# A change to a kernel

A Trainium2 kernel in Tile. Each change is traced through the code before it is run; then its result is given, and at the end why.

## The inputs

From the reference program:

~~~python
kernel_name = 'mk_xattn_seq_d4_seqx_r4_b4bd35'
~~~

The reference program's inputs, by name, type and shape:

~~~text
x: float32 [4, 512, 512]
ctx_2048: float32 [4, 512, 512]
mask_Bx1xSxS2_ff0: float32 [4, 1, 512, 512]
mask_BxS2_ik0: int32 [4, 512]
L0_xattn_Wq: float32 [512, 512]
L0_xattn_bq: float32 [512]
L0_xattn_Wk: float32 [512, 128]
L0_xattn_bk: float32 [128]
L0_xattn_Wv: float32 [512, 128]
L0_xattn_bv: float32 [128]
L0_xattn_Wo: float32 [512, 512]
L0_xattn_bo: float32 [512]
L0_xattn_gamma: float32 [512]
L0_xattn_beta: float32 [512]
L1_xattn_ln1_w: float32 [512]
L1_xattn_ln1_b: float32 [512]
L1_xattn_ln2_w: float32 [512]
L1_xattn_ln2_b: float32 [512]
L1_xattn_maa_x: float32 [512]
L1_xattn_maa_w: float32 [512]
L1_xattn_maa_k: float32 [512]
L1_xattn_maa_v: float32 [512]
L1_xattn_maa_r: float32 [512]
L1_xattn_maa_g: float32 [512]
L1_xattn_maa_w1: float32 [512, 160]
L1_xattn_maa_w2: float32 [5, 32, 512]
L1_xattn_time_decay: float32 [512]
L1_xattn_decay_w1: float32 [512, 64]
L1_xattn_decay_w2: float32 [64, 512]
L1_xattn_faaaa: float32 [32, 16, 1]
L1_xattn_Wr: float32 [512, 512]
L1_xattn_Wk: float32 [512, 512]
L1_xattn_Wv: float32 [512, 512]
L1_xattn_Wg: float32 [512, 512]
L1_xattn_Wo: float32 [512, 512]
L1_xattn_gn_w: float32 [512]
L1_xattn_gn_b: float32 [512]
L1_xattn_fmaa_k: float32 [512]
L1_xattn_fmaa_r: float32 [512]
L1_xattn_fWk: float32 [512, 512]
L1_xattn_fWr: float32 [512, 512]
L1_xattn_fWv: float32 [512, 512]
L2_xattn_ln1_w: float32 [512]
L2_xattn_ln1_b: float32 [512]
L2_xattn_ln2_w: float32 [512]
L2_xattn_ln2_b: float32 [512]
L2_xattn_maa_x: float32 [512]
L2_xattn_maa_w1: float32 [512, 160]
L2_xattn_maa_w2: float32 [5, 32, 512]
L2_xattn_maa_stack: float32 [5, 512]
L2_xattn_time_decay: float32 [512]
L2_xattn_decay_w1: float32 [512, 64]
L2_xattn_decay_w2: float32 [64, 512]
L2_xattn_faaaa: float32 [32, 16]
L2_xattn_Wr: float32 [512, 512]
L2_xattn_Wk: float32 [512, 512]
L2_xattn_Wv: float32 [512, 512]
L2_xattn_Wg: float32 [512, 512]
L2_xattn_Wo: float32 [512, 512]
L2_xattn_gn_w: float32 [512]
L2_xattn_gn_b: float32 [512]
L2_xattn_ffn_maa_k: float32 [512]
L2_xattn_ffn_maa_r: float32 [512]
L2_xattn_ffn_Wk: float32 [512, 512]
L2_xattn_ffn_Wr: float32 [512, 512]
L2_xattn_ffn_Wv: float32 [512, 512]
L3_xattn_q_w: float32 [512, 512]
L3_xattn_q_b: float32 [512]
L3_xattn_kv_w: float32 [512, 1024]
L3_xattn_kv_b: float32 [1024]
L3_xattn_out_w: float32 [512, 512]
L3_xattn_out_b: float32 [512]
L3_xattn_postnorm_w: float32 [512]
L3_xattn_mlp_w1: float32 [512, 2048]
L3_xattn_mlp_b1: float32 [2048]
L3_xattn_mlp_w2: float32 [2048, 512]
L3_xattn_mlp_b2: float32 [512]
~~~

## The kernel

This version passes the check below. Parts that the changes do not touch are left out, as marked.

~~~python
from contextlib import ExitStack
import concourse.bass as bass
import concourse.tile as tile
from concourse import mybir
from concourse._compat import with_exitstack
from concourse.masks import make_identity
F32 = mybir.dt.float32
I32 = mybir.dt.int32
AF = mybir.ActivationFunctionType
ALU = mybir.AluOpType
AX = mybir.AxisListType
PSUM = bass.MemoryType.PSUM
P = 128
B, L, C = 4, 512, 512
KC = C // P
LT = L // P
HS = 16
TS = 256
BUFS = {"mix": 4, "cx": 3}
NW = 4
NVEC = 15
(V_MAAX, V_MAA, V_DECAY, V_LN1W, V_LN1B, V_GNW, V_GNB, V_LN2W, V_LN2B, V_FK, V_FR) = (
# ... lines 23 to 25 left out
def tile_xattn_rwkv_perceiver(ctx: ExitStack, tc: tile.TileContext, t: dict, out: bass.AP):
    nc = tc.nc
    const = ctx.enter_context(tc.tile_pool(name="const", bufs=1))
    xpool = ctx.enter_context(tc.tile_pool(name="xres", bufs=1))
    wpool = ctx.enter_context(tc.tile_pool(name="w", bufs=NW))
    ident = const.tile([P, P], F32, name="ident")
    make_identity(nc, ident)
    mhalf = const.tile([P, TS // 4], F32, name="mhalf")
    nc.gpsimd.memset(mhalf, -0.5)
    def group_mask(n, name):
        g = P // n
        m = const.tile([P, n], F32, name=name)
        nc.gpsimd.memset(m, 1.0)
        nc.gpsimd.affine_select(
            out=m, in_=m, compare_op=ALU.is_ge, fill=0.0, base=0, pattern=[[-g, n]], channel_multiplier=1
        )
        nc.gpsimd.affine_select(
            out=m, in_=m, compare_op=ALU.is_ge, fill=0.0, base=g - 1, pattern=[[g, n]], channel_multiplier=-1
        )
        return m
    mask16 = group_mask(8, "mask16")
    xn = [[xpool.tile([P, C], F32, name=f"x_{b}_{lt}") for lt in range(LT)] for b in range(B)]
    def load_w(src, name):
        w = wpool.tile([P, KC, C], F32, tag="w", name=name)
        nc.sync.dma_start(w, src.rearrange("(k p) n -> p k n", p=P))
        return w
    def row_bcast(pool, src, n, name):
        r = pool.tile([P, n], F32, name=name)
        nc.sync.dma_start(r, src[None, :].to_broadcast([P, n]))
        return r
    def mm(ps, pairs):
        for i, (lhsT, rhs) in enumerate(pairs):
            nc.tensor.matmul(ps, lhsT, rhs, start=(i == 0), stop=(i == len(pairs) - 1))
    def inv_sqrt(pool, var, n, scale, eps, tag):
        r = pool.tile([P, n], F32, tag=tag, name=tag)
        nc.vector.tensor_scalar(r, var, scale, eps, ALU.mult, ALU.add)
        nc.gpsimd.tensor_tensor(r, r, mhalf[:, :n], ALU.pow)
        return r
    def layer_norm(pool, tiles, eps, dst):
        n = len(tiles)
        mv = pool.tile([P, n, 2], F32, tag="ln_mv", name="ln_mv")
        for i, x in enumerate(tiles):
            st = pool.tile([P, 6], F32, tag="ln_st", name="ln_st", bufs=2)
            nc.vector.bn_stats(st, x)
            nc.vector.bn_aggr(mv[:, i, :], st)
        rstd = inv_sqrt(pool, mv[:, :, 1], n, 1.0, eps, "ln_rs")
        for i, x in enumerate(tiles):
            nc.vector.tensor_scalar(dst[i], x, mv[:, i, 0:1], rstd[:, i : i + 1], ALU.subtract, ALU.mult)
    psum = {}
    def psum_tile(shape, name):
        pool, tag = psum["p"]
        return pool.tile(shape, F32, tag=tag, name=name)
    def layer0(ahead, ep):
        NG, NKV, HD = 4, 8, 16
        NR = 4
        with (
            tc.tile_pool(name="l0c", bufs=1) as cp,
            tc.tile_pool(name="l0b", bufs=2) as bp,
            tc.tile_pool(name="l0s", bufs=2) as sp,
            tc.tile_pool(name="l0ps", bufs=7, space=PSUM) as ps_s,
            tc.tile_pool(name="l0po", bufs=1, space=PSUM) as ps_o,
        ):
            wk = cp.tile([P, KC, P], F32, name="wk")
            nc.sync.dma_start(wk, t["L0_Wk"].rearrange("(k p) n -> p k n", p=P))
            bk = cp.tile([P, 1], F32, name="bk")
            nc.sync.dma_start(bk, t["L0_bk"][:, None])
            bq = cp.tile([P, NG], F32, name="bq")
# ... lines 93 to 95 left out
            pm2 = cp.tile([P, 2], F32, name="pm2")
            nc.vector.tensor_reduce(pm2, par, AX.X, ALU.add)
            bkm = cp.tile([P, 2], F32, name="bkm")
            nc.vector.tensor_scalar(bkm, pm2, bk, None, ALU.mult)
            one2 = cp.tile([P, 2], F32, name="one2")
# ... lines 101 to 105 left out
            mxs = cp.tile([P, 2, LT, P], F32, name="mxs")
            nc.gpsimd.memset(mxs, 0.0)
            st = {}
            FIRST, PIECE, TURN, SUMS, LAST = range(5)
            def halves(ps, pairs):
                for i, (lhsT, rhs) in enumerate(pairs):
                    if i == len(pairs) // 2:
                        yield 1, PIECE
                    nc.tensor.matmul(ps, lhsT, rhs, start=(i == 0), stop=(i == len(pairs) - 1))
            def loads(b):
                nonlocal wq, wv, bv
                d = st[b] = {"q": [None] * NG, "nm": [None] * LT, "nmT": [None] * LT, "o2": None}
                cT = d["cT"] = wpool.tile([P, KC, L], F32, tag="w", name="cT")
# ... lines 119 to 122 left out
                xT = d["xT"] = wpool.tile([P, KC, L], F32, tag="w", name="xT")
                nc.sync.dma_start(xT, t["xT"][:, b * L : (b + 1) * L].rearrange("(k p) n -> p k n", p=P))
                if wv is None:
                    wv = cp.tile([P, KC, P], F32, name="wv")
# ... lines 127 to 129 left out
            def mask(b, lt):
                nm = st[b]["nm"][lt] = bp.tile([P, L], F32, tag="nm", name="nm", bufs=5)
                nc.sync.dma_start(nm, t["mask0"][b, 0, lt * P : (lt + 1) * P, :])
            def residual(b):
                nonlocal wo, bo, gamma, beta
                if wo is None:
                    wo = load_w(t["L0_Wo"], "l0_wo")
                    bo = row_bcast(cp, t["L0_bo"], C, "bo")
                    gamma = row_bcast(cp, t["L0_gamma"], C, "gamma")
                    beta = row_bcast(cp, t["L0_beta"], C, "beta")
                for lt in range(LT):
                    nc.sync.dma_start(xn[b][lt], t["x"][b, lt * P : (lt + 1) * P, :])
                st[b]["rows"] = bo, gamma, beta
            def rows_again(b):
                rows = wpool.tile([P, KC, C], F32, tag="w", name="rows")
                for i, n in enumerate(("bo", "gamma", "beta")):
                    nc.sync.dma_start(rows[:, i], t["L0_" + n][None, :].to_broadcast([P, C]))
                st[b]["rows"] = rows[:, 0], rows[:, 1], rows[:, 2]
                st[b]["o3"] = sp.tile([P, LT, KC, P], F32, tag="aT", name="o3s", bufs=5)
            def keys(b):
                d = st[b]
                km = d["km"] = bp.tile([P, 2, L], F32, tag="km", name="km")
                pk = ps_s.tile([P, L], F32, tag="s", name="pk")
                yield from halves(pk, [(wk[:, k, :], d["cT"][:, k, :]) for k in range(KC)])
                for a in range(2):
                    nc.scalar.activation(
                        km[:, a, :], pk, AF.Identity, bias=bkm[:, a : a + 1], scale=pm2[:, a : a + 1]
                    )
            def vals(b):
                d = st[b]
                vp = d["vp"] = bp.tile([P, LT, NKV, 2 * HD], F32, tag="vp", name="vp")
                nc.gpsimd.memset(vp, 0.0)
                nc.gpsimd.memset(vp[:, :, :, HD : HD + 1], 1.0)
                pv = ps_s.tile([P, LT, NKV, HD], F32, tag="s", name="pv")
# ... lines 164 to 174 left out
            def query(b, g):
                d = st[b]
                q = d["q"][g] = bp.tile([P, L], F32, tag="q", name="q", bufs=3)
                pq = ps_s.tile([P, L], F32, tag="s", name="pq")
                yield from halves(pq, [(wq[:, k, g * P : (g + 1) * P], d["xT"][:, k, :]) for k in range(KC)])
                nc.scalar.activation(q, pq, AF.Identity, bias=bq[:, g : g + 1], scale=0.25)
            def maskT(b, s):
                d = st[b]
                pt = ps_s.tile([P, L], F32, tag="s", name="ptm")
                for lt in range(LT):
                    nc.tensor.transpose(pt[:, lt * P : (lt + 1) * P], d["nm"][lt][:, s * P : (s + 1) * P], ident)
                nmT = d["nmT"][s] = bp.tile([P, L], F32, tag="nmT", name="nmT", bufs=5)
                nc.scalar.copy(nmT, pt)
            def scores(u):
# ... lines 189 to 191 left out
                for r in range(NR):
                    rs = slice(32 * r, 32 * r + 32)
                    psc = ps_s.tile([P, L], F32, tag="s", name="psc")
# ... lines 195 to 203 left out
                for r in range(NR):
                    sc = sp.tile([P, L], F32, tag="sc", name="sc", bufs=1)
# ... lines 206 to 209 left out
            def lowered(u):
                b, g, a, _ = u
                d = st[b]
                pt = ps_s.tile([P, LT, P], F32, tag="s", name="pmx")
                for lt in range(LT):
                    nc.tensor.transpose(pt[:, lt, :], mxs[:, a, lt, :], ident)
                q2 = d["q2", a] = sp.tile([P, L], F32, tag="q2", name="q2")
                nc.vector.tensor_tensor(q2, d["q"][g], pt.rearrange("p l q -> p (l q)"), ALU.subtract)
            def turned(u, s, aT):
                b, g, a, _ = u
                d = st[b]
                w = sp.tile([P, NR, L], F32, tag="aT", name="aT", bufs=5)
                aT.append(w)
                nmT = d["nmT"][s]
                n = NR if u == units[-1] else 1
                for r in range(NR):
                    rs = slice(32 * r, 32 * r + 32)
                    pst = ps_s.tile([P, L], F32, tag="s", name="pst")
                    nc.tensor.matmul(
                        pst,
                        d["km"][rs, a, s * P : (s + 1) * P],
                        d["q2", a][rs, :],
                        start=True,
                        stop=True,
                        tile_position=(32 * r, 0),
                    )
                    if r < n:
                        nc.vector.tensor_tensor(w[:, r, :], pst, nmT, ALU.add)
                    else:
                        nc.scalar.copy(w[:, r, :], pst)
                if n < NR:
                    nc.gpsimd.tensor_tensor(
                        w[:, n:, :], w[:, n:, :], nmT[:, None, :].to_broadcast([P, NR - n, L]), ALU.add
                    )
            def weights(s, aT):
                w = aT[s].rearrange("p r l -> p (r l)")
                nc.scalar.activation(w, w, AF.Exp)
            def values(u, aT, po, s):
                b, g, a, _ = u
                for r in range(NR):
                    nc.tensor.matmul(
                        po[32 * r : 32 * r + 32, :],
                        st[b]["vp"][:, s, 2 * r + a, :],
                        aT[s][:, r, :],
                        start=(s == 0),
                        stop=(s == LT - 1),
                        tile_position=(0, 32 * r),
                    )
            def outputs(u, po):
                b, g, a, _ = u
                d = st[b]
                o1 = sp.tile([P, L], F32, tag="o1", name="o1")
                nc.scalar.copy(o1, po)
                yield 1, PIECE
                pn = ps_s.tile([P, LT, NR, 2 * HD], F32, tag="s", name="pn")
# ... lines 265 to 269 left out
                if d["o2"] is None:
                    d["o2"] = [
                        sp.tile([P, NR, 2, NG, HD], F32, tag="o2", name="o2", bufs=2 * LT) for _ in range(LT)
                    ]
                rs = sp.tile([P, LT, NR], F32, tag="rs", name="rs")
# ... lines 275 to 282 left out
            def finish(b, lt):
# ... lines 284 to 288 left out
                pt = ps_s.tile([P, KC, P], F32, tag="s", name="pt2")
                for k in range(KC):
                    nc.tensor.transpose(pt[:, k, :], o2[:, k * P : (k + 1) * P], ident)
                y = st[b]["o3"][:, lt] if final else sp.tile([P, KC, P], F32, tag="o1", name="o3")
                nc.scalar.copy(y, pt)
                yield (1 + lt if final else 2), PIECE
                pp = ps_s.tile([P, C], F32, tag="s", name="pp")
# ... lines 296 to 304 left out
                mv = ep.tile([P, 2, 2], F32, tag="mv_mix", name="ln_mv")[:, 0]
                s6 = ep.tile([P, 6], F32, tag="ln_st", name="ln_st", bufs=4)
# ... lines 307 to 314 left out
            NU = len(units) // B
            todo = {}
            def later(i, ph, f, *args):
                todo.setdefault((i, ph), []).append(lambda: f(*args))
            def spread(i, gen):
                at = next(gen, None)
                if at:
                    later(i + at[0], at[1], spread, i + at[0], gen)
            def piece(i, f, *args):
                later(i, PIECE, lambda: spread(i, f(*args)))
            def values_of(u, aT, s, box):
                if s == 0:
                    box.append(ps_o.tile([P, L], F32, tag="o", name="po"))
                values(u, aT, box[0], s)
            def outputs_of(i, u, box):
                spread(i, outputs(u, box[0]))
# ... lines 331 to 381 left out
    def recurrent(lp, ep):
        NI = 4
        NT = TS // P
        units = [(li, b, hf) for li in (1, 2) for b in range(B) for hf in range(L // TS)]
        orders = {1: "wkvrg", 2: "kwvrg"}
        G = 2 * NI
        TP = TS // 2
        EARLY, SOON, MID, LATE = range(4)
        mp = sp = pvr = pyp = W = A = None
        k32 = group_mask(32, "k32")
        ksel = lp.tile([P, 4, 32], F32, name="ksel")
        nc.vector.tensor_copy(ksel, k32[:, None, :].to_broadcast([P, 4, 32]))
        kself = ksel.rearrange("p a h -> p (a h)")
        g32 = lp.tile([P, 32], F32, name="g32")
        nc.vector.tensor_reduce(g32, ident.rearrange("p (a h) -> p h a", a=4), AX.X, ALU.add)
        gm32 = lp.tile([P, 32], F32, name="gm32")
        nc.vector.tensor_scalar(gm32, g32, 1.0 / HS, None, ALU.mult)
        vsel = lp.tile([P, 32, 4], F32, name="vsel")
        nc.vector.tensor_copy(vsel, g32[:, :, None].to_broadcast([P, 32, 4]))
        vself = vsel.rearrange("p h a -> p (h a)")
        gsel = lp.tile([P, 4, 32], F32, name="gsel")
        nc.vector.tensor_copy(gsel, g32[:, None, :].to_broadcast([P, 4, 32]))
        gself = gsel.rearrange("p a h -> p (a h)")
        gmean = lp.tile([P, P], F32, name="gmean")
        nc.vector.tensor_scalar(gmean, gself, 1.0 / HS, None, ALU.mult)
        rp = lp.tile([P, TS], F32, name="rp")
        nc.gpsimd.memset(rp, 0.0)
        stT = lp.tile([P, KC, B, 2], F32, name="stT")
# ... lines 410 to 412 left out
        def load_small(li):
            n = f"L{li}_"
            d = small[li] = {}
            vec = d["vec"] = lp.tile([P, KC, NVEC], F32, tag="vec", name=n + "vec", bufs=2)
            nc.sync.dma_start(vec, t[n + "vec"].rearrange("(k p) v -> p k v", p=P))
            vk = d["vk"] = lp.tile([P, NI, NVEC], F32, tag="veck", name=n + "veck", bufs=2)
            nc.sync.dma_start(vk, t[n + "vec"].rearrange("(p i) v -> p i v", i=NI))
            u = d["u"] = lp.tile([P, NI], F32, tag="u", name=n + "u", bufs=2)
            nc.sync.dma_start(u, t[n + "u"].rearrange("h (a i) -> (h a) i", i=NI))
            vp = lp.tile([P, NI, NVEC], F32, tag="vecp", name=n + "vecp", bufs=1)
# ... lines 423 to 426 left out
            gn = d["gn"] = lp.tile([P, NI, 2], F32, tag="gnv", name=n + "gn", bufs=2)
            nc.vector.tensor_scalar(gn, vp[:, :, V_GNW : V_GNB + 1], 0.5, None, ALU.mult)
            w1 = d["w1"] = lp.tile([P, KC, 160], F32, tag="w1", name=n + "w1")
            nc.sync.dma_start(w1, t[n + "maa_w1"].rearrange("(k p) n -> p k n", p=P))
            w2 = d["w2"] = lp.tile([P, C], F32, tag="w2", name=n + "w2")
            nc.sync.dma_start(w2, t[n + "maa_w2"][0:4].rearrange("f d c -> (f d) c"))
            dw1 = d["dw1"] = lp.tile([P, KC, 64], F32, tag="dw1", name=n + "dw1")
            nc.sync.dma_start(dw1, t[n + "decay_w1"].rearrange("(k p) n -> p k n", p=P))
            dw2 = d["dw2"] = lp.tile([96, C], F32, tag="dw2", name=n + "dw2")
# ... lines 436 to 439 left out
        def perm(w, i):
            return w.rearrange("p (m i) -> p i m", i=NI)[:, i]
        def flat(a):
            return a.rearrange("p a l -> p (a l)")
        def pairs(a):
            return a.rearrange("p i (m o) -> p i o m", o=2)
        def firsts(a):
            return a[:, :, :TP]
        def seconds(a):
            return a[:, :, TP:]
        def stats(tag, tiles):
            mv = ep.tile([P, NT, 2], F32, tag="mv_" + tag, name="ln_mv")
            for i, x in enumerate(tiles):
                s6 = ep.tile([P, 6], F32, tag="ln_st", name="ln_st", bufs=4)
                nc.vector.bn_stats(s6, x)
                nc.vector.bn_aggr(mv[:, i, :], s6)
            nm = mv[:, :, 0]
            nc.vector.tensor_scalar(nm, nm, -1.0, None, ALU.mult)
            rstd = inv_sqrt(ep, mv[:, :, 1], NT, 1.0, 1e-5, "rs_" + tag)
            nc.gpsimd.tensor_tensor(nm, nm, rstd, ALU.mult)
            return nm, rstd
        def scaled(tag, tiles, nm, rstd):
            if mp:
                z = mp.tile([P, NT, C], F32, tag=tag, name="z", bufs=BUFS[tag])
            else:
                z = wpool.tile([P, 2, NT, C], F32, tag="w", name="z0")[:, 0]
            for i, x in enumerate(tiles):
                nc.scalar.activation(
                    z[:, i], x, AF.Identity, bias=nm[:, i : i + 1], scale=rstd[:, i : i + 1]
                )
            return z
        def turned(z, vec, xa, wi, bi):
            for k in range(0, KC, 2):
                pt = psum_tile([P, 2, NT, P], "ptn")
                for a in range(2):
                    for i in range(NT):
                        nc.tensor.transpose(pt[:, a, i, :], z[:, i, (k + a) * P : (k + a + 1) * P], ident)
                for a in range(2):
                    nc.scalar.activation(
                        xa[:, k + a],
                        pt[:, a].rearrange("p i l -> p (i l)"),
                        AF.Identity,
                        bias=vec[:, k + a, bi : bi + 1],
                        scale=vec[:, k + a, wi : wi + 1],
                    )
        def added(dst, src):
            nc.gpsimd.dma_start(dst, src, accum_op=ALU.add)
        def shift(sx, cur, before):
            nc.gpsimd.tensor_tensor(sx[:, :, 1:], cur[:, :, : TS - 1], cur[:, :, 1:], ALU.subtract)
            nc.gpsimd.tensor_tensor(sx[:, :, 0], before, cur[:, :, 0], ALU.subtract)
        st = {}
        def mixes(q):
            li, b, hf = units[q]
            n = f"L{li}_"
            if li not in small:
                load_small(li)
            c = small[li]
            vec, order = c["vec"], orders[li]
            d = st[q] = {}
            full = [P, NI, TS]
            cur = lp.tile([P, KC, TS], F32, tag="xa", name="xa")
            tiles = xn[b][hf * NT : (hf + 1) * NT]
            nm, rstd = stats("mix", tiles)
            yield -12 if q == 1 else -10, EARLY
            z = scaled("mix", tiles, nm, rstd)
            yield -11 if q == 1 else -9, EARLY
            turned(z, vec, cur, V_LN1W, V_LN1B)
            last = d["last"] = ep.tile([P, KC], F32, tag="last", name="last")
            nc.scalar.copy(last, cur[:, :, TS - 1])
            yield -11 if q == 1 else -9, MID
            if mp:
                sx = mp.tile([P, KC, TS], F32, tag="sx", name="sx", bufs=1)
            else:
                both = wpool.tile([P, 2, KC, TS], F32, tag="w", name="sx0")
                sx, mix = both[:, 0], both[:, 1]
            shift(sx, cur, stT[:, :, b, 1] if hf == 0 else st[q - 1]["last"])
            yield (-10, EARLY) if q == 1 else (-9, LATE)
            if mp:
                mix = mp.tile([P, KC, TS], F32, tag="mix", name="mixx", bufs=BUFS["mix"])
            for k in range(KC):
                nc.vector.scalar_tensor_tensor(
                    mix[:, k], sx[:, k], vec[:, k, V_MAAX : V_MAAX + 1], cur[:, k], ALU.mult, ALU.add
                )
            yield (-10, MID) if q == 1 else (-8, EARLY)
            th = lp.tile([P, 2, TS], F32, tag="th", name="th")
            pm = psum_tile([P, TS], "pm")
            mm(pm, [(c["w1"][:, k, :P], mix[:, k, :]) for k in range(KC)])
            nc.scalar.activation(th[:, 0, :], pm, AF.Tanh)
            pm = psum_tile([P, TS], "pm")
            for k in range(KC):
                nc.tensor.matmul(
                    pm[64:96],
                    c["w1"][:, k, P:],
                    mix[:, k, :],
                    start=(k == 0),
                    stop=(k == KC - 1),
                    tile_position=(0, 64),
                )
            nc.scalar.activation(th[64:96, 1, :], pm[64:96], AF.Tanh)
            ms = {}
            def second(pair):
                for x in pair:
                    ms[x] = mp.tile([P, KC, TS], F32, tag="mix", name="mix_" + x, bufs=BUFS["mix"])
                for k in range(0, KC, 2):
                    pms = {x: psum_tile([P, 2, TS], "pmm") for x in pair}
                    for a in range(2):
                        for x in pair:
                            f = order.index(x)
                            r, w = (32 * f, c["w2"]) if f < 4 else (64, c["dw2"])
                            nc.tensor.matmul(
                                pms[x][:, a, :],
                                w[r : r + 32, (k + a) * P : (k + a + 1) * P],
                                th[r : r + 32, f // 4, :],
                                start=True,
                                stop=True,
                                tile_position=(r, 0),
                            )
                    for x in pair:
                        i = V_MAA + order.index(x)
                        for a in range(2):
                            nc.scalar.activation(
                                ms[x][:, k + a, :], pms[x][:, a, :], AF.Identity, bias=vec[:, k + a, i : i + 1]
                            )
            def mixed(pair):
                for x in pair:
                    nc.vector.tensor_tensor(ms[x], ms[x], sx, ALU.mult)
                    if q:
                        added(ms[x], cur)
                    else:
                        nc.vector.tensor_tensor(ms[x], ms[x], cur, ALU.add)
            def product(x):
                dst = d[x] = mp.tile(full, F32, tag="o_" + x, name="o_" + x, bufs=1 if x == "v" else 2)
                dst4 = dst.rearrange("p i (o m) -> p i o m", o=2)
                wx = load_w(t[n + "W" + x], n + "w" + x)
                for i in range(0, NI, 2):
                    pm = psum_tile([P, 2, TS], "pm")
                    for a in range(2):
                        if x in "kr":
                            mm(pm[:, a, :], [(perm(wx[:, k], i + a), ms[x][:, k, :]) for k in range(KC)])
                            continue
                        for k in range(KC):
                            for j in range(4):
                                nc.tensor.matmul(
                                    pm[32 * j : 32 * j + 32, a, :],
                                    wx[:, k].rearrange("p (h j i) -> p j i h", j=4, i=NI)[:, j, i + a],
                                    ms[x][:, k, :],
                                    start=(k == 0),
                                    stop=(k == KC - 1),
                                    tile_position=(0, 32 * j),
                                )
                    if x == "g":
                        nc.scalar.activation(dst[:, i : i + 2, :], pm, AF.Tanh, scale=0.5)
                        gates.append((flat(dst[:, i : i + 2, :]), flat(pm)))
                        continue
                    pm4 = pairs(pm)
                    nc.scalar.copy(dst4[:, i : i + 2], pm4)
                    if x == "r":
                        for a in range(2):
                            nc.scalar.activation(
                                ruk[:, i + a, :].rearrange("p (o m) -> p o m", o=2),
                                pm4[:, a],
                                AF.Copy,
                                scale=c["u"][:, i + a : i + a + 1],
                            )
            gates = []
            def gated():
                for dst, pm in gates:
                    nc.vector.scalar_tensor_tensor(dst, dst, 1.0, pm, ALU.add, ALU.mult)
            yield (-7, EARLY) if q == 1 else (-8, LATE)
            second("wk")
            yield -7, MID if q == 1 else EARLY
            second("vr")
            yield -7, LATE
            mixed("wk")
            yield -6, LATE
            if hf == 0:
                S = d["S"] = sp.tile([P, NI, HS], F32, tag="S", name="S")
                nc.sync.dma_start(
                    S.rearrange("p s t -> p (s t)"),
                    t["ctx"][b, 2 : 2 + HS, :].rearrange("s (q f) -> (s q) f", f=NI * HS),
                )
            pm = psum_tile([P, TS], "pm")
            mm(pm[:64], [(c["dw1"][:, k], ms["w"][:, k, :]) for k in range(KC)])
            td = sp.tile([64, TS], F32, tag="td", name="td", bufs=1)
            nc.scalar.activation(td, pm[:64], AF.Tanh)
            mixed("vr")
            yield -5, EARLY
            w = d["w"] = mp.tile(full, F32, tag="o_w", name="o_w", bufs=1)
            mg = ms["g"] = mp.tile([P, KC, TS], F32, tag="mix", name="mix_g", bufs=BUFS["mix"])
            ig = V_MAA + order.index("g")
            for i in range(0, NI, 2):
                pm, pmg = psum_tile([P, 2, TS], "pm"), psum_tile([P, 2, TS], "pmm")
                for a in range(2):
                    nc.tensor.matmul(
                        pm[:, a, :], perm(c["dw2"][:64], i + a), td, start=True, stop=True, tile_position=(0, 0)
                    )
                    nc.tensor.matmul(
                        pmg[:, a, :],
                        c["dw2"][64:96, (i + a) * P : (i + a + 1) * P],
                        th[64:96, 1, :],
                        start=True,
                        stop=True,
                        tile_position=(64, 0),
                    )
                for a in range(2):
                    nc.scalar.activation(
                        w[:, i + a, :].rearrange("p (o m) -> p o m", o=2),
                        pairs(pm)[:, a],
                        AF.Exp,
                        bias=c["vk"][:, i + a, V_DECAY : V_DECAY + 1],
                    )
                for a in range(2):
                    nc.scalar.activation(mg[:, i + a, :], pmg[:, a, :], AF.Identity, bias=vec[:, i + a, ig : ig + 1])
            nc.scalar.activation(w, w, AF.Exp, scale=-1.0)
            yield -5, MID
            product("k")
            yield -4, MID
            if q > 0:
                product("v")
            else:
                ruk = mp.tile(full, F32, tag="mix", name="ruk", bufs=BUFS["mix"])
                product("r")
            yield -4, LATE
            mixed("g")
            yield -3, MID
            if q > 0:
                ruk = mp.tile(full, F32, tag="mix", name="ruk", bufs=BUFS["mix"])
                product("r")
            else:
                product("v")
                repeated(0, 0)
            yield -2, EARLY
            k, r = d["k"], d["r"]
            nc.gpsimd.tensor_tensor(ruk, ruk, k, ALU.mult)
            rk = mp.tile([P, NI, TP], F32, tag="rk", name="rk", bufs=1)
            nc.vector.tensor_tensor(rk, seconds(r), firsts(k), ALU.mult)
            D = d["D"] = mp.tile([P, NI, TP], F32, tag="D", name="D", bufs=1)
            nc.vector.tensor_tensor(D, firsts(w), seconds(w), ALU.mult)
            nc.vector.tensor_tensor(seconds(r), seconds(r), firsts(w), ALU.mult)
            if q > 0:
                yield -2, MID
                product("g")
            yield -2, LATE
            nc.vector.tensor_tensor(firsts(k), firsts(k), seconds(w), ALU.mult)
            if q > 0:
                gated()
            yield 0, EARLY
            pm = psum_tile([P, TS + TP], "al")
            mm(pm[:, :TS], [(kself, ruk[:, i, :]) for i in range(NI)])
            mm(pm[:, TS:], [(kself, rk[:, i, :]) for i in range(NI)])
            al = sp.tile([P, TS], F32, tag="al", name="al", bufs=1)
            nc.scalar.copy(al, pm[:, :TS])
            yield 0, SOON
            nc.vector.tensor_tensor(
                rk, firsts(d["v"]), pm[:, None, TS:].to_broadcast([P, NI, TP]), ALU.mult
            )
            yield 0, LATE
            y = d["y"] = mp.tile(full, F32, tag="y", name="y")
            nc.gpsimd.tensor_tensor(y, d["v"], al[:, None, :].to_broadcast(full), ALU.mult)
            nc.gpsimd.tensor_tensor(seconds(y), seconds(y), rk, ALU.add)
            if q == 0:
                product("g")
                yield 1, LATE
                gated()
        vrs = {}
        def repeated(q, e):
            vr = vrs[q, e] = pvr.tile([P, 4, 2, TS], F32, tag="vr", name="vr")
            v = st[q]["v"]
            for a in range(4):
                rs = slice(32 * a, 32 * a + 32)
                nc.tensor.matmul(
                    vr[:, a].rearrange("p f l -> p (f l)"),
                    vself[rs],
                    flat(v[rs, 2 * e : 2 * e + 2, :]),
                    start=True,
                    stop=True,
                    tile_position=(32 * a, 0),
                )
        kvs, ys = {}, {}
        def begun(g):
            q, e, i = place(g)
            d = st[q]
            if units[q][2]:
                d["S"] = st[q - 1]["S"]
            kv = kvs[g] = mp.tile([P, 8, TP + 1], F32, tag="kv", name="kv")
            for half, dst in ((seconds, kv), (firsts, A)):
                nc.vector.tensor_tensor(
                    dst[:, :, 1:],
                    half(vrs[q, e].rearrange("p q f l -> p (q f) l")),
                    half(d["k"][:, i : i + 1, :]).to_broadcast([P, 8, TP]),
                    ALU.mult,
                )
            nc.vector.tensor_copy(quarters(kv)[:, :, :, 0], states(q)[:, i, e])
            if g == 0:
                nc.vector.tensor_tensor(flat(kv), flat(kv), flat(A), ALU.add)
            else:
                added(flat(kv), flat(A))
            nc.scalar.copy(W[g % 2][:, :, 1:], d["D"][:, i : i + 1, :].to_broadcast([P, 8, TP]))
        def place(g):
            q, j = divmod(g, G)
            return q, j // NI, j % NI
        def quarters(kv):
            return kv.rearrange("p (q f) l -> p q f l", f=2)
        def states(q):
            return st[q]["S"].rearrange("p i (q e f) -> p i e q f", e=2, f=2)
        def scan(g):
            q, e, i = place(g)
            d = st[q]
            kv = kvs.pop(g)
            nc.vector.tensor_tensor_scan(flat(kv), flat(W[g % 2]), flat(kv), 0.0, ALU.mult, ALU.add)
            if units[q][2] == 0:
                nc.vector.tensor_copy(states(q)[:, i, e], quarters(kv)[:, :, :, TP])
            for h in range(2):
                y = ys[g, h] = mp.tile([P, 4, 2, TP], F32, tag="ry", name="ry", bufs=4)
                nc.vector.tensor_tensor(
                    y,
                    kv[:, 4 * h : 4 * h + 4, None, :TP].to_broadcast([P, 4, 2, TP]),
                    d["r"][:, i].rearrange("p (o m) -> p o m", o=2)[:, None].to_broadcast([P, 4, 2, TP]),
                    ALU.mult,
                )
        def summed(g):
            q, e, i = place(g)
            d = st[q]
            if i == 0:
                d["py"] = pyp.tile([P, 2, TS], F32, tag="y", name="py")
            for a in range(4):
                nc.tensor.matmul(
                    d["py"][32 * a : 32 * a + 32],
                    k32,
                    ys[g, a // 2][:, 2 * (a % 2) : 2 * (a % 2) + 2].rearrange("p v o m -> p v (o m)"),
                    start=(i == 0),
                    stop=(i == NI - 1),
                    tile_position=(0, 32 * a),
                )
            del ys[g, 0], ys[g, 1]
        def taken(g):
            q, e, i = place(g)
            ye = st[q]["y"][:, 2 * e : 2 * e + 2, :]
            nc.vector.tensor_tensor(ye, st[q]["py"], ye, ALU.add)
        def outputs(q):
            li, b, hf = units[q]
            n = f"L{li}_"
            c, d = small[li], st[q]
            y = d["y"]
            NQ = TS // 4
            full = [P, NI, TS]
            mean = sp.tile([P, TS], F32, tag="mean", name="mean", bufs=1)
            nc.gpsimd.tensor_tensor(mean, y[:, 0, :], y[:, 1, :], ALU.add)
            yield 8, LATE
            for i in range(2, NI):
                nc.gpsimd.tensor_tensor(mean, mean, y[:, i, :], ALU.add)
            yield 9, EARLY
            pm = psum_tile([P, TS], "pmean")
            mm(pm, [(gmean, mean)])
            nc.scalar.copy(mean, pm)
            yield 9, LATE
            nc.vector.tensor_tensor(y, y, mean[:, None, :].to_broadcast(full), ALU.subtract)
            yield 10, EARLY
            sq = mp.tile(full, F32, tag="cx", name="sq", bufs=BUFS["cx"])
            nc.scalar.activation(sq, y, AF.Square)
            yield 10, SOON
            var = psum_tile([P, NQ], "var")
            for i in range(NI):
                for a in range(4):
                    nc.tensor.matmul(
                        var[32 * a : 32 * a + 32],
                        gm32,
                        sq[:, i, NQ * a : NQ * a + NQ],
                        start=(i == 0),
                        stop=(i == NI - 1),
                        tile_position=(0, 32 * a),
                    )
            yield 10, LATE
            rstd = sp.tile([P, NQ], F32, tag="gn_rs", name="gn_rs")
            nc.vector.tensor_scalar(rstd, var, 1.0, 1e-5, ALU.mult, ALU.add)
            yield 11, EARLY
            nc.gpsimd.tensor_tensor(rstd, rstd, mhalf[:, :NQ], ALU.pow)
            yield 12, LATE
            for a in range(4):
                rs = slice(32 * a, 32 * a + 32)
                nc.scalar.copy(rp[rs, NQ * a : NQ * a + NQ], rstd[rs])
            yield 13, EARLY
            pm = psum_tile([P, TS], "pbc")
            mm(pm, [(gself, rp)])
            bc = sp.tile([P, TS], F32, tag="mean", name="bc", bufs=1)
            nc.scalar.copy(bc, pm)
            yield 13, LATE
            nc.vector.tensor_tensor(y, y, bc[:, None, :].to_broadcast(full), ALU.mult)
            yield 14, EARLY
            yg = mp.tile(full, F32, tag="cx", name="yg", bufs=BUFS["cx"])
            for i in range(NI):
                nc.scalar.activation(
                    yg[:, i].rearrange("p (m o) -> p o m", o=2),
                    y[:, i].rearrange("p (o m) -> p o m", o=2),
                    AF.Identity,
                    bias=c["gn"][:, i, 1:2],
                    scale=c["gn"][:, i, 0:1],
                )
            nc.gpsimd.tensor_tensor(yg, yg, d["g"], ALU.mult)
            yield 15, MID
            wo = wpool.tile([P, NI, C], F32, tag="w", name=n + "wo")
            for a in range(4):
                nc.sync.dma_start(
                    wo[32 * a : 32 * a + 32], t[n + "Wo"].rearrange("(h a i) n -> a h i n", a=4, i=NI)[a]
                )
            pms = []
            for lt in range(NT):
                pm = psum_tile([P, C], "pm")
                mm(pm, [(yg[:, i, lt * P : (lt + 1) * P], wo[:, i, :]) for i in range(NI)])
                pms.append(pm)
            yield 15, LATE
            for lt in range(NT):
                x = xn[b][hf * NT + lt]
                nc.vector.tensor_tensor(x, pms[lt], x, ALU.add)
        def channels(q):
            li, b, hf = units[q]
            n = f"L{li}_"
            vec, d = small[li]["vec"], st[q]
            xs = xn[b][hf * NT : (hf + 1) * NT]
            nm, rstd = stats("cx", xs)
            yield 21, EARLY
            z = scaled("cx", xs, nm, rstd)
            yield 22, EARLY
            cur = mp.tile([P, KC, TS], F32, tag="xc", name="xc", bufs=1)
            turned(z, vec, cur, V_LN2W, V_LN2B)
            last = d["lastc"] = sp.tile([P, KC], F32, tag="lastc", name="lastc")
            nc.scalar.copy(last, cur[:, :, TS - 1])
            yield 22, MID
            sx = mp.tile([P, KC, TS], F32, tag="sxc", name="sxc", bufs=1)
            shift(sx, cur, stT[:, :, b, 0] if hf == 0 else st[q - 1]["lastc"])
            def shifted(name, i):
                dst = mp.tile([P, KC, TS], F32, tag="cx", name=name, bufs=BUFS["cx"])
                for k in range(KC):
                    nc.scalar.activation(dst[:, k], sx[:, k], AF.Copy, scale=vec[:, k, i : i + 1])
                added(dst, cur)
                return dst
            yield 23, EARLY
            xk = shifted("xk", V_FK)
            yield 23, LATE
            xr = shifted("xr", V_FR)
            yield 24, MID
            kk = mp.tile([P, KC, TS], F32, tag="cx", name="kk", bufs=BUFS["cx"])
            fk = load_w(t[n + "fWk"], n + "fk")
            for m in range(0, KC, 2):
                pm = psum_tile([P, 2, TS], "pm")
                for a in range(2):
                    mm(pm[:, a, :], [(fk[:, k, (m + a) * P : (m + a + 1) * P], xk[:, k, :]) for k in range(KC)])
                nc.scalar.activation(kk[:, m : m + 2, :], pm, AF.Relu)
                nc.scalar.activation(kk[:, m : m + 2, :], kk[:, m : m + 2, :], AF.Square, scale=0.5**0.5)
            yield 25, MID
            fr = load_w(t[n + "fWr"], n + "fr")
            rr = flat(xr).rearrange("p (i c) -> p i c", i=NT)
            prs = []
            for lt in range(NT):
                pr = psum_tile([P, C], "pr")
                mm(pr, [(xr[:, k, lt * P : (lt + 1) * P], fr[:, k, :]) for k in range(KC)])
                prs.append(pr)
            for lt in range(NT):
                nc.scalar.activation(rr[:, lt], prs[lt], AF.Tanh, scale=0.5)
            yield 26, MID
            fv = load_w(t[n + "fWv"], n + "fv")
            pvs = []
            for lt in range(NT):
                ls = slice(lt * P, (lt + 1) * P)
                pv = psum_tile([P, C], "pv")
                mm(pv, [(kk[:, k, ls], fv[:, k, :]) for k in range(KC)])
                pvs.append(pv)
            yield 27, EARLY
            for lt in range(NT):
                nc.vector.scalar_tensor_tensor(rr[:, lt], rr[:, lt], 1.0, pvs[lt], ALU.add, ALU.mult)
            yield 27, LATE
            for lt in range(NT):
                added(xs[lt], rr[:, lt])
        first = mixes(0)
        for _ in range(6):
            at = next(first)
            yield
        steps = {}
        def follow(q, at, gen):
            g, ph = at
            steps.setdefault((G * q + g, ph), []).append((q, gen))
        follow(0, at, first)
        for q in range(len(units)):
            if q > 0:
                follow(q, (-13 if q == 1 else -11, LATE), mixes(q))
            follow(q, (6, LATE), outputs(q))
            follow(q, (19, LATE), channels(q))
        end = G * len(units)
        with (
            tc.tile_pool(name="rm", bufs=2) as mp,
            tc.tile_pool(name="rs", bufs=2) as sp,
            tc.tile_pool(name="rpv", bufs=1, space=PSUM) as pvr,
            tc.tile_pool(name="rpy", bufs=1, space=PSUM) as pyp,
            tc.tile_pool(name="rpp", bufs=3, space=PSUM) as pp,
        ):
            psum["p"] = pp, "p"
            W = [mp.tile([P, 8, TP + 1], F32, tag=f"W{i}", name=f"W{i}", bufs=1) for i in range(2)]
            A = mp.tile([P, 8, TP + 1], F32, tag="A", name="A", bufs=1)
            for z in (*W, A):
                nc.gpsimd.memset(z[:, :, 0:1], 0.0)
            for g in range(at[0], end + 28):
                if 0 < g <= end:
                    summed(g - 1)
                if -1 <= g < end - 1:
                    begun(g + 1)
                if 0 <= g < end:
                    scan(g)
                if 0 < g < end - 2 and g % NI == NI - 2:
                    repeated(*place(g + 2)[:2])
                for ph in (EARLY, SOON, MID, LATE):
                    for q, gen in steps.pop((g, ph), ()):
                        at = next(gen, None)
                        if at:
                            follow(q, at, gen)
                    if ph == MID and 0 < g <= end and g % NI == 0:
                        taken(g - 1)
    def layer3():
        NH, HD, N = 16, 32, 2 * L
        NB = N // P
        NR = 4
        T2 = 2 * P
        with (
            tc.tile_pool(name="l3c", bufs=1) as cp,
            tc.tile_pool(name="l3b", bufs=1) as bp,
            tc.tile_pool(name="l3s", bufs=2) as sp,
            tc.tile_pool(name="l3ps", bufs=7, space=PSUM) as ps_s,
            tc.tile_pool(name="l3po", bufs=1, space=PSUM) as ps_o,
        ):
            cols = cp.tile([P, KC, 3], F32, name="cols3")
            nc.sync.dma_start(cols, t["L3_cols"].rearrange("(k p) v -> p k v", p=P))
            nc.vector.tensor_scalar(cols[:, :, 0], cols[:, :, 0], -1.0 / HD, None, ALU.mult)
            vb = row_bcast(cp, t["L3_vb"], C, "vb")
            ones = cp.tile([P, 32], F32, name="ones")
            nc.gpsimd.memset(ones, 1.0)
            zeros = cp.tile([P, L], F32, name="zeros")
            nc.gpsimd.memset(zeros, 0.0)
            ob = row_bcast(cp, t["L3_ob"], C, "ob")
            b1 = cp.tile([P, 4 * KC], F32, name="b1")
            nc.sync.dma_start(b1, t["L3_b1"])
            b2 = row_bcast(cp, t["L3_b2"], C, "b2")
            st = [{} for _ in range(B)]
            def begin(b):
                d = st[b]
                cT = d["cT"] = bp.tile([P, KC, L], F32, tag="cT", name="cT")
                nc.sync.dma_start(cT, t["ctxT"][:, b * L : (b + 1) * L].rearrange("(k p) n -> p k n", p=P))
                mi = sp.tile([P, L], I32, tag="sc", name="mi")
                nc.sync.dma_start(mi, t["mask3"][b : b + 1, :].to_broadcast([P, L]))
                nm = bp.tile([P, L], F32, tag="nm", name="nm", bufs=2)
                nc.vector.tensor_scalar(nm, mi, 0.0, 1e30, ALU.is_equal, ALU.mult)
                d["nm"] = nm, zeros
                mci = bp.tile([P, LT], I32, tag="mci", name="mci", bufs=2)
                nc.sync.dma_start(mci, t["mask3"][b].rearrange("(s p) -> p s", p=P))
                mc = d["mc"] = bp.tile([P, LT], F32, tag="mc", name="mc", bufs=2)
                nc.vector.tensor_scalar(mc, mci, 0.0, -1e30, ALU.is_equal, ALU.mult)
                xT = d["xT"] = bp.tile([P, KC, L], F32, tag="xT", name="xT")
                for k in range(KC):
                    pt = ps_s.tile([P, L], F32, tag="s", name="ptx")
                    for i in range(LT):
                        nc.tensor.transpose(pt[:, i * P : (i + 1) * P], xn[b][i][:, k * P : (k + 1) * P], ident)
                    nc.scalar.copy(xT[:, k, :], pt)
                    if k % 2:
                        yield
            def prep(b, m):
                d = st[b]
                ms = slice(m * P, (m + 1) * P)
                w3 = {}
                for x in "qkv":
                    w3[x] = bp.tile([P, KC, P], F32, tag="w3" + x, name="w3" + x)
                    nc.sync.dma_start(w3[x], t["L3_W" + x][:, ms].rearrange("(k p) n -> p k n", p=P))
                q = d["q", m] = bp.tile([P, L], F32, tag="q", name="q", bufs=3)
                pm = ps_s.tile([P, L], F32, tag="s", name="pq")
                mm(pm, [(w3["q"][:, k, :], d["xT"][:, k, :]) for k in range(KC)])
                nc.scalar.activation(q, pm, AF.Identity, bias=cols[:, m, 0:1], scale=-1.0 / HD)
                yield
                kT = d["k", m] = bp.tile([P, 2, L], F32, tag="kT", name="kT", bufs=3)
                v = d["v", m] = bp.tile([P, NB, P], F32, tag="v", name="v", bufs=3)
                for a, src in enumerate((d["cT"], d["xT"])):
                    pm = ps_s.tile([P, L], F32, tag="s", name="pk")
                    mm(pm, [(w3["k"][:, k, :], src[:, k, :]) for k in range(KC)])
                    nc.scalar.activation(kT[:, a, :], pm, AF.Identity, bias=cols[:, m, 1:2])
                    yield
                    pm = ps_s.tile([P, LT, P], F32, tag="s", name="pv")
                    for j in range(LT):
                        mm(pm[:, j, :], [(src[:, k, j * P : (j + 1) * P], w3["v"][:, k, :]) for k in range(KC)])
                    nc.vector.tensor_tensor(
                        v[:, a * LT : (a + 1) * LT, :],
                        pm,
                        vb[:, None, ms].to_broadcast([P, LT, P]),
                        ALU.add,
                    )
                    yield
            def row_scores(lhsT, rhs, name):
                ps = []
                for r in range(NR):
                    rs = slice(32 * r, 32 * r + 32)
                    psc = ps_s.tile([P, L], F32, tag="s", name=name)
                    nc.tensor.matmul(psc, lhsT[rs], rhs[rs], start=True, stop=True, tile_position=(32 * r, 0))
                    ps.append(psc)
                return ps
            def least(u, lt, a):
                b, m = u
                d = st[b]
                if (lt, a) == (0, 0):
                    d["mx", m] = sp.tile([P, 2, LT, NR], F32, tag="mx", name="mx", bufs=2)
                mx = d["mx", m]
                ps = row_scores(d["q", m][:, lt * P : (lt + 1) * P], d["k", m][:, a, :], "psc")
                for r in range(NR):
                    sc = sp.tile([P, L], F32, tag="sc", name="sc", bufs=2)
                    nc.vector.tensor_tensor_reduce(
                        sc,
                        ps[r],
                        d["nm"][a],
                        1.0,
                        mx[:, 0, lt, r : r + 1] if a else 3.0e38,
                        ALU.add,
# ... lines 1055 to 1057 left out
            def spread(u):
                b, m = u
                d = st[b]
                mb = d["mb"] = sp.tile([P, NR, L], F32, tag="mb", name="mb", bufs=1)
                for r in range(NR):
                    pb = ps_s.tile([P, L], F32, tag="s", name="pb")
                    for lt in range(LT):
                        nc.tensor.transpose(
                            pb[:, lt * P : (lt + 1) * P], d["mx", m][:, 1, lt, r : r + 1].to_broadcast([P, P]), ident
                        )
                    nc.scalar.copy(mb[:, r, :], pb)
            def turned(u, s):
                b, m = u
                d = st[b]
                ps = row_scores(d["k", m][:, s // LT, s % LT * P : (s % LT + 1) * P], d["q", m], "pst")
                w = d["w", s] = sp.tile([P, NR, L], F32, tag="aT", name="aT", bufs=3)
                for r in range(NR):
                    nc.vector.tensor_tensor(w[:, r, :], ps[r], d["mb"][:, r, :], ALU.subtract)
                wf = w.rearrange("p r l -> p (r l)")
                if s < LT:
                    nc.scalar.activation(wf, wf, AF.Exp, bias=d["mc"][:, s : s + 1], scale=-1.0)
                else:
                    nc.scalar.activation(wf, wf, AF.Exp, scale=-1.0)
                if s == 1:
                    acc = d["acc", m] = sp.tile([P, NR, L], F32, tag="acc", name="acc", bufs=1)
                    nc.gpsimd.tensor_tensor(acc, d["w", 0], w, ALU.add)
                elif s > 1:
                    nc.gpsimd.tensor_tensor(d["acc", m], d["acc", m], w, ALU.add)
            def columns(po, lhsT, rhs, **kw):
                for r in range(NR):
                    nc.tensor.matmul(
                        po[32 * r : 32 * r + 32, :], lhsT(r), rhs[:, r, :], tile_position=(0, 32 * r), **kw
                    )
            def values(u, s):
                b, m = u
                d = st[b]
                if s == 0:
                    d["po"] = ps_o.tile([P, L], F32, tag="o", name="po")
# ... lines 1096 to 1099 left out
                if s == NB - 1:
                    if "y" not in d:
                        d["y"] = bp.tile([P, KC, L], F32, tag="y", name="y")
                    nc.scalar.copy(d["y"][:, m, :], d["po"])
            def counted(u):
                b, m = u
                d = st[b]
                pn = ps_s.tile([P, L], F32, tag="s", name="pn")
                columns(pn, lambda r: ones, d["acc", m], start=True, stop=True)
                rs = d["rs", m] = sp.tile([P, L], F32, tag="sc", name="rs")
                nc.vector.reciprocal(rs, pn)
            def divided(u):
                b, m = u
                d = st[b]
                y = d["y"][:, m, :]
                nc.vector.tensor_tensor(y, y, d["rs", m], ALU.mult)
            def finish(b):
# ... lines 1117 to 1120 left out
                for lt in range(LT):
                    pm = ps_s.tile([P, C], F32, tag="s", name="pout")
                    mm(pm, [(y[:, k, lt * P : (lt + 1) * P], wo[:, k, :]) for k in range(KC)])
                    x = xn[b][lt]
                    ao = sp.tile([P, C], F32, tag="ao", name="ao", bufs=4)
                    nc.vector.tensor_tensor(ao, pm, ob, ALU.add)
                    nc.vector.tensor_tensor(ao, ao, x, ALU.add)
                    sq = sp.tile([P, C], F32, tag="sc", name="sq")
                    ss = sp.tile([P, 1], F32, tag="ss", name="ss")
# ... lines 1130 to 1135 left out
                for h in range(L // T2):
                    nT = bp.tile([P, KC, T2], F32, tag="nT", name="nT", bufs=2)
                    for k in range(0, KC, 2):
                        pt = ps_s.tile([P, 2, 2, P], F32, tag="s", name="ptn")
# ... lines 1140 to 1154 left out
                for h in range(L // T2):
                    nT = nTs[h]
                    for j in range(4):
                        m1 = load_w(t["L3_W1"][:, j * C : (j + 1) * C], f"l3_m1_{j}")
                        hT = bp.tile([P, KC, T2], F32, tag="hT", name="hT", bufs=2)
                        for m in range(0, KC, 2):
                            pm = ps_s.tile([P, 2, T2], F32, tag="s", name="ph")
# ... lines 1162 to 1170 left out
                        for i in range(2):
                            lt = 2 * h + i
                            pm = ps_s.tile([P, C], F32, tag="s", name="po2")
# ... lines 1174 to 1178 left out
            def chain(*gens):
                for x in gens:
                    yield from x
            def piece(*gens):
                return any(next(x, NB) is None for x in gens)
            units = [(b, m) for b in range(B) for m in range(KC)]
            NU = NB * len(units)
            def behind(i):
                if i < NU - NB * (KC - 1) + 2:
                    return 38 * ((1 - i) % (NB * KC)) // (NB * KC)
                return sum(0.75 if j < NU - NB else 1.35 if j < NU else 2 for j in range(i + 1, NU + NB))
            LAG = 2
# ... lines 1191 to 1234 left out
    E = mybir.EngineType
    with (
        tc.manual_schedule(engines={E.PE, E.DVE, E.Activation, E.Pool}),
        tc.tile_pool(name="rl", bufs=1) as lp,
        tc.tile_pool(name="rt", bufs=2) as ep,
# ... lines 1240 to 1287 left out
def kernel(**inputs):
# ... lines 1289 to 1293 left out
    for name, a in _layout({k: np.asarray(v) for k, v in inputs.items()}).items():
        arrays[f"in_{name}"] = a
        aps[name] = nc.dram_tensor(f"in_{name}", a.shape, mybir.dt.from_np(a.dtype), kind="ExternalInput").ap()
    out = nc.dram_tensor("out", (B, L, C), F32, kind="ExternalOutput").ap()
# ... lines 1298 to 1302 left out
~~~

## The check

Each version is built for the chip and then run in the instruction-level simulator with its race detector on. The run must end, and the outputs must be finite and agree with the reference within bounds. A version can fail by a data race, a semaphore race, a deadlock, NaN or inf, wrong values, a read of memory that it has not written, or a refusal by the build. The simulator fills memory that was never written with NaN and refuses most reads of bytes that still belong to an earlier tile. Tile gives a tile its slot at its first write; tiles of one tag take their slots in the order in which the code first writes them, while other ready work may be reordered; a deadlock over slots is found when the kernel is built.

## Change 1, to the kernel above

~~~diff
--- before.py
+++ after.py
@@ -669,6 +669,8 @@
                 product("v")
                 repeated(0, 0)
             yield -2, EARLY
+            if q > 0:
+                product("g")
             k, r = d["k"], d["r"]
             nc.gpsimd.tensor_tensor(ruk, ruk, k, ALU.mult)
             rk = mp.tile([P, NI, TP], F32, tag="rk", name="rk", bufs=1)
@@ -676,10 +678,7 @@
             D = d["D"] = mp.tile([P, NI, TP], F32, tag="D", name="D", bufs=1)
             nc.vector.tensor_tensor(D, firsts(w), seconds(w), ALU.mult)
             nc.vector.tensor_tensor(seconds(r), seconds(r), firsts(w), ALU.mult)
-            if q > 0:
-                yield -2, MID
-                product("g")
-            yield -2, LATE
+            yield -2, MID
             nc.vector.tensor_tensor(firsts(k), firsts(k), seconds(w), ALU.mult)
             if q > 0:
                 gated()
@@ -859,7 +858,7 @@
             nm, rstd = stats("cx", xs)
             yield 21, EARLY
             z = scaled("cx", xs, nm, rstd)
-            yield 22, EARLY
+            yield 22, SOON
             cur = mp.tile([P, KC, TS], F32, tag="xc", name="xc", bufs=1)
             turned(z, vec, cur, V_LN2W, V_LN2B)
             last = d["lastc"] = sp.tile([P, KC], F32, tag="lastc", name="lastc")
~~~

### Trace

1. The hunks in order.
 - Hunk 1 puts `product("g")` for q > 0 directly after `yield -2, EARLY`, ahead of the `ruk`, `rk`, `D` and `seconds(r)` work. It touches tag `o_g` (bufs=2), one `w` slot, PSUM tag `p` (3 slots, two tiles) and `gates`.
 - Hunk 2 removes the old `yield -2, MID` plus `product("g")`. `yield -2, LATE` becomes `yield -2, MID`, so the `firsts(k)` multiply and `gated()` run in MID, for q = 0 as well.
 - Hunk 3 moves the `turned` of `channels` from (22, EARLY) to (22, SOON).

2. Operands of the moved product. `ms["g"]` is finished by `mixed("g")`, issued after `yield -4, LATE`, two steps earlier. `wx` is loaded inside `product`. `dst` is SBUF written by ScalarE, and `pm` is [P, 2, 256] F32, 2048 bytes, one bank. No operand is new, and the writers precede the reads in the code.

3. PSUM slots: can tag `p` jam? `gates` holds two tiles from (8q-2, EARLY) to (8q-2, MID). Between them, offsets congruent to 6 modulo 8 are mixes -10 (`scaled`, no PSUM), outputs 14 (`yg`, no PSUM) and channels 22 SOON (`turned`, two `ptn` tiles, one at a time). The third slot serves `ptn`. Even if the second `ptn` waited for a gate slot, `gated()` on DVE needs only the earlier Tanh and matmuls, and nothing ahead of it on DVE reads `ptn` or `cur` of channels. PSUM closes.

4. The `firsts(k)` multiply one phase earlier: `ruk*k` on Pool and `rk` on DVE both read the old k, and both stand before the yield. The tracked dependency on the `o_k` tile keeps the write behind them. For q = 0 the same lines hold, and `gates` is filled later, after `yield 0, LATE`. This closes.

5. SBUF tag `o_g`: `bufs=1 if x == "v" else 2` gives two slots. Who last reads the g of unit q-2? `outputs(q-2)` does, with `nc.gpsimd.tensor_tensor(yg, yg, d["g"], ALU.mult)` after `yield 14, EARLY`, which is absolute step 8(q-2)+14 = 8q-2, phase EARLY. The new `product("g")` of unit q stands in that same step and phase, so the order inside the list decides.

6. List order for q = 2, step 14. `mixes(2)` resumes at (-3, MID), absolute (13, MID), and its `yield -2, EARLY` appends it to `steps[(14, EARLY)]` then. `outputs(0)` resumes at (13, LATE) after `yield 13, LATE`, and its `yield 14, EARLY` appends it afterwards. The loop `for q, gen in steps.pop((g, ph), ())` follows append order, so `mixes(2)` runs before `outputs(0)`.

7. Slots by hand. g of unit 0 is written at (0, LATE), slot one. g of unit 1 is written at 8-2 = (6, EARLY), slot two. g of unit 2 is the third tile, first written by `nc.scalar.activation(dst[:, i : i + 2, :], pm, AF.Tanh, scale=0.5)` in (14, EARLY). A slot is needed there. Unit 0's g is still to be read by the Pool multiply in `outputs(0)`. Unit 1's g is read only at 8+14 = step 22.

8. Could ScalarE run the `outputs(0)` work first? That Pool multiply reads `yg`, which comes from four `nc.scalar.activation(... AF.Identity ...)` calls issued after the Tanh in the code. `tc.manual_schedule(engines={E.PE, E.DVE, E.Activation, E.Pool})` names Activation, so its written order stands; the Trainium skill's PSUM page also says the ScalarE queue is strict FIFO. The Tanh of unit 2 waits for the Pool read of unit 0's g, the Pool read waits for `yg`, and `yg` stands behind the Tanh. The cycle is closed and depends on no timing.

9. Was this cycle absent before? The old product stood in (14, MID), behind every EARLY entry of step 14, so `yg` and the Pool multiply of `outputs(0)` came first. The removed MID yield carried that order.

10. Middle and last trips: for q = 9, step 70, `outputs(7)` is appended from (69, LATE) and `mixes(9)` from (69, MID). For q = 15, step 118, the order is the same. Every q from 2 on has the inversion, and q = 2 meets it first.

11. Hunk 3 for completeness: `cur` tag `xc` is written in SOON and `shift` reads it in MID, still after it. `turned` lands ahead of its readers. This closes.

12. Weighing: PSUM use, k reuse and the `turned` move close. The two-slot `o_g` tag meets a third writer ahead of the last reader's producer on the same in-order engine, certain on every schedule. The forecast is a slot deadlock, found when the kernel is built.

Verdict before the run: it deadlocks (chance of passing: 4 in 100).

### Result

The version deadlocked.

~~~text
DeadlockException: Deadlock detected!
Tile L2_w1_10645 (needed by I-10646, InstDMACopy from kernel.py::430) is waiting for a slot of tag 'w1' of pool 'rl' (bufs=1); all of that tag's slots are held by L1_w1_1609.
Tile L2_w2_10647 (needed by I-10648, InstDMACopy from kernel.py::432) is waiting for a slot of tag 'w2' of pool 'rl' (bufs=1); all of that tag's slots are held by L1_w2_1611.
Tile L2_dw1_10649 (needed by I-10650, InstDMACopy from kernel.py::434) is waiting for a slot of tag 'dw1' of pool 'rl' (bufs=1); all of that tag's slots are held by L1_dw1_1613.
Tile L2_dw2_10651 (needed by I-10652, InstDMACopy from kernel.py::436) is waiting for a slot of tag 'dw2' of pool 'rl' (bufs=1); all of that tag's slots are held by L1_dw2_1615.
Tile S_9737 (needed by I-9738, InstDMACopy from kernel.py::617) is waiting for a slot of tag 'S' (without tag= or offset=, a tile's tag is its name) of pool 'rs' (bufs=2); all of that tag's slots are held by S_7215, S_8423.
Tile o_g_7467 (needed by I-7503, InstActivation from kernel.py::591) is waiting for a slot of tag 'o_g' (without tag= or offset=, a tile's tag is its name) of pool 'rm' (bufs=2); all of that tag's slots are held by o_g_6536, o_g_6937.
Tile L1_wg_8040 (needed by I-8041, InstDMACopy from kernel.py::50) is waiting for a slot of tag 'w' of pool 'w' (bufs=4); all of that tag's slots are held by L1_wk_7824, L1_wo_7589, L1_wr_7978, L1_wv_7875.
If the tiles on a line above must be live at the same time, raise bufs= for their tag or give some of them another tag.
  line 1297, in kernel: with tile.TileContext(nc) as tc:
~~~

## Trying a fix

Steps 5 to 8 found it: o_g_7467, needed by the Tanh I-7503 at line 591, waits while o_g_6536 and o_g_6937 hold both slots. Hunk 1's EARLY product set it off. The repair must issue that product after the step's EARLY `yg` work; SOON does, before MID `gated()`.

~~~diff
--- before.py
+++ after.py
@@ -670,6 +670,4 @@
                 repeated(0, 0)
             yield -2, EARLY
-            if q > 0:
-                product("g")
             k, r = d["k"], d["r"]
             nc.gpsimd.tensor_tensor(ruk, ruk, k, ALU.mult)
@@ -679,4 +677,7 @@
             nc.vector.tensor_tensor(D, firsts(w), seconds(w), ALU.mult)
             nc.vector.tensor_tensor(seconds(r), seconds(r), firsts(w), ALU.mult)
+            if q > 0:
+                yield -2, SOON
+                product("g")
             yield -2, MID
             nc.vector.tensor_tensor(firsts(k), firsts(k), seconds(w), ALU.mult)
~~~

In SOON, unit q's Tanh stands behind the `yg` activations and Pool multiply of unit q-2, so an `o_g` slot can come free. `turned` of channels q-3 shares that phase but was appended one step earlier; its `ptn` tiles precede the two gate tiles, which MID frees. Tag `cx` holds only `z` and `yg` then, of three slots. The remaining risk is an ordering hidden by the first deadlock. Chance of passing: 91 in 100.

The patched version passed the check.

The run confirms that issuing the product in SOON removes the slot cycle, and no second fault showed in the check; the patched version was not run on a chip. The patch cures the fault for the check. It gives up the EARLY place of `product("g")` but keeps it one phase ahead of the old MID. The PSUM and `cx` counts in the forecast, and the `turned` hunk, were not tested alone.

## Why change 1 failed

The rule comes from the code (two buffers, fixed order) and the message: a tile's first write must not be issued ahead of work on the same in-order engine that the last use of the tile it replaces waits for. Before the change the MID yield protected these lines, since every EARLY entry of the step, the Pool read included, was issued before the product.

On a chip. The build stops while the instructions are being ordered, so no program exists and nothing reaches a chip.

The trace in hindsight. The forecast was right. Step 6 decided it by working out the append order within (14, EARLY), and step 8 closed the loop through the ScalarE order. The message confirms the tag, its two slots and the activation as the waiting instruction.

One side remark in step 7 is false: "Unit 1's g is read only at 8+14 = step 22". `gated()` reads it as well, through `scalar_tensor_tensor(dst, dst, 1.0, pm, ...)`, at (6, MID). The read at step 22 is the last one, so the slot is still held at step 14 and the finding stands. Step 1 also errs where it has `gated()` run in MID "for q = 0 as well": that call stands under `if q > 0:`, and unit 0 runs `gated()` only after `yield 1, LATE`; only the `firsts(k)` multiply moves for q = 0.

The failing run did not settle the closures of steps 3, 4 and 11. The patched version keeps the earlier `firsts(k)` multiply and the `turned` move and passed, which agrees with steps 4 and 11 but tests neither alone. For step 3 the gate tiles are now held from SOON to MID, so the longer hold from EARLY was not run to the end. No deciding step rests on a left-out line.

To carry over. When a tile's first write is moved earlier on an engine whose order is fixed, count its tag's live tiles. If no slot is free, take the order of issue, down to the append order within a shared step and phase, and check that nothing which the last use of the tile to be replaced waits for, nor that use itself if it runs on the same engine, is issued behind the new first write. A last use on another engine may be issued later, as long as nothing it waits for stands behind that write.
